# A change to a kernel

A Trainium2 kernel in raw Bass. Each change is traced through the code before it is run; then its result is given, and at the end why.

## The inputs

From the reference program:

~~~python
kernel_name = 'mk_lm_tower_d1_tok_ids768_r4_17db94'
~~~

The reference program's inputs, by name, type and shape:

~~~text
x: int32 [16, 512]
L0_tok_wte: float32 [50257, 192]
L0_tok_W_proj: float32 [512, 192]
L0_tok_ln_w: float32 [192]
L0_tok_ln_b: float32 [192]
L0_tok_W_val: float32 [512, 192]
L0_tok_W_out: float32 [192, 512]
L0_tok_trace0: float32 [8, 64, 64]
L0_attn_w_qkv: float32 [192, 576]
L0_attn_w_out: float32 [192, 192]
L0_ffn_w_fc: float32 [768, 192]
L0_ffn_b_fc: float32 [768]
L0_ffn_w_proj: float32 [192, 768]
L0_ffn_b_proj: float32 [192]
L0_ffn_alpha_e: float32 [3]
L0_ffn_alpha_r: float32 [3]
~~~

## The kernel

This version passes the check below. Parts that the changes do not touch are left out, as marked.

~~~python
from contextlib import ExitStack
import numpy as np
import concourse.bass as bass
from concourse import mybir
F32 = mybir.dt.float32
BF16 = mybir.dt.bfloat16
F32R = mybir.dt.float32r
I32 = mybir.dt.int32
ACT = mybir.ActivationFunctionType
ALU = mybir.AluOpType
AX_X = mybir.AxisListType.X
P = 128
B, S, D = 16, 512, 192
C = D // 2
CH = 8
TS = S // CH
LAG = 2
NG = TS // 4
NR = NG // 2
TH, TD = 8, 64
NH, HD = 12, 16
NT = S // P
HID, HC = 768, 6
EPS = 1e-5
DECAY = 0.99
UPDATE = 0.1 / (B * (S - LAG))
SCALE = float(D) ** -0.5
EMBED = [96, 144, 192]
RATIO = [2, 3, 4]
QPARTS = [0, 0, 1, 0, 1, 2]
KPARTS = [0, 1, 0, 2, 1, 0]
ST = 6 * HD
MAXIMA = NH * NT
STEPS = 24
LATE_MAX_AT = 0
H0_AT = (1, 2)
KEYS_AT = (3, 4)
NORM_AT = (5, 6)
PROJECT_AT = (8, 10, 11, 12)
LAST_SUMS_AT = 9
SUMS_AT = (13, 21)
HEADS_AT = (14, 15)
OUT_AT = (16, 19)
EARLY_MAX_AT = 17
VALUES_AT = (6, 10, 14, 18, 22)
LAST_VALUES_AT = 1
MAX_AT = [(int(s != KEYS_AT[0]), int(s in VALUES_AT + (LAST_VALUES_AT,)), int(s in VALUES_AT + (LAST_VALUES_AT,)),
           int(s in H0_AT + PROJECT_AT + OUT_AT), int(s in PROJECT_AT + (SUMS_AT[1] - 2,))) for s in range(STEPS)]
assert sum(sum(counts) for counts in MAX_AT) == MAXIMA
MAX_ALONE = [(0, 0, 0, 2, 2) if s in PROJECT_AT else (0, 0, 0, 0, 16 * (abs(s - EARLY_MAX_AT) == 1))
             for s in range(STEPS)]
LOTS = [(0, 8), (8, NH)]
W0_USES = [(0, 0), (1, 1), (2, 2), (3, 0), (4, 1)]
W0_PIECES = [(0, 0, 0, 0, 96), (0, 96, 1, 0, 32), (1, 0, 1, 32, 64), (1, 64, 0, 0, 64), (2, 0, 0, 64, 32),
             (2, 32, 1, 0, 96), (3, 0, 0, 0, 96), (3, 96, 1, 0, 32), (4, 0, 1, 32, 64)]
MIX_STEPS = 17 + 9 + 1
def wait(eng, sem, value):
    if not (isinstance(value, int) and value <= 0):
        eng.wait_ge(sem, value)
def wait_apart(eng, sem, value, passed):
    wait(eng, sem, value)
    if not isinstance(value, int):
        eng.sem_inc(passed, 1)
def tower(nc, ids, wte, wpT, wvT, wpN, woT, t0T, lnw, lnb, wqk, wout, w0T, bfc, w1T, bproj,
          al_e, al_r, out):
    lnx_d = nc.dram_tensor("lnx_d", [B, C, 2, S], F32).ap()
    parts_d = nc.dram_tensor("parts_d", [3, 4 * C, S], BF16).ap()
    h0_d = nc.dram_tensor("h0_d", [B, P, NT * D], F32).ap()
    y_d = nc.dram_tensor("y_d", [B, P, NT * D], F32).ap()
    with ExitStack() as top:
        places = {}
        def sb(name, shape, dt, ctx=top):
            places[name] = -(-nc.sbuf_base // 32) * 32
            return ctx.enter_context(nc.sbuf_tensor(name, shape, dt))
        def sem(name):
            return top.enter_context(nc.semaphore(name))
        ps = top.enter_context(nc.psum_tensor("ps", [P, 8, 512], F32))
        ident = sb("ident", [P, P], F32)
        M = sb("M", [C, 2, D], F32)
# ... lines 80 to 87 left out
        wout_s = sb("wout_s", [C, 2, D], F32)
        half = sb("half", [P, 8], F32)
        lnxb = sb("lnxb", [C, 2, S], F32)
        ae = sb("ae", [P, 3], F32)
        ar = sb("ar", [P, 3], F32)
# ... lines 93 to 96 left out
        ema = sb("ema", [C, 9], F32)
        c0 = sb("c0", [C, 2, HID], F32)
        c1 = sb("c1", [P, HC, D], F32)
        c0b = sb("c0b", [P, HC], F32)
        c1b = sb("c1b", [P, D], F32)
        wide = sb("wide", [P, 2 * B * S], F32)
        passed = sem("passed")
        d_const = sem("d_const")
        d_ffn = sem("d_ffn")
        g_const = sem("g_const")
        g_mask = sem("g_mask")
        d_al = sem("d_al")
        v_mix = sem("v_mix")
        v_wqk = sem("v_wqk")
        p_w0 = sem("p_w0")
        d_x = sem("d_x")
        d_lnx = [sem(f"d_lnx{k}") for k in range(4)]
        chain = [0]
        def step(dve, ins):
            chain[0] += 1
            ins.then_inc(v_mix, 1)
            dve.wait_ge(v_mix, chain[0])
        def mix_start(dve):
            dve.wait_ge(d_al, 32)
            dve.wait_ge(g_mask, 12)
            for i in range(3):
                step(dve, dve.tensor_scalar(a[:, 3 * i:3 * i + 3], ar[:, :], ae[:, i:i + 1], None, ALU.mult))
            step(dve, dve.memset(c0[:, :, :], 0.0))
            step(dve, dve.memset(c1[:, :, :], 0.0))
            step(dve, dve.memset(c0b[:, :], 0.0))
            step(dve, dve.memset(c1b[:, :], 0.0))
            step(dve, dve.tensor_scalar(ema[:, :], a[0:C, :], em[:, 0:1], None, ALU.mult))
            for ij in range(9):
                step(dve, dve.tensor_scalar(hma[:, ij, :], hm[:, ij, :], a[:, ij:ij + 1], None, ALU.mult))
        def mix(dve, ij):
            i, j = ij // 3, ij % 3
            e, h = EMBED[i], RATIO[j] * EMBED[i]
            dve.tensor_scalar(c0[:, 0, 0:h], c0[:, 0, 0:h], a[0:C, ij:ij + 1], None, ALU.add)
            if i:
                upper = a[0:C, ij:ij + 1] if i == 2 else ema[:, ij:ij + 1]
                dve.tensor_scalar(c0[:, 1, 0:h], c0[:, 1, 0:h], upper, None, ALU.add)
            for k in range((h + P - 1) // P):
                dve.tensor_scalar(c1[:, k, 0:e], c1[:, k, 0:e], hma[:, ij, k:k + 1], None, ALU.add)
            dve.tensor_tensor(c0b[:, :], c0b[:, :], hma[:, ij, :], ALU.add)
            step(dve, dve.tensor_scalar(c1b[:, 0:e], c1b[:, 0:e], a[:, ij:ij + 1], None, ALU.add))
        def mix_end(dve):
            dve.wait_ge(d_ffn, 16 * 4)
            dve.tensor_tensor(w0[:, :, :], w0[:, :, :], c0[:, :, :], ALU.mult)
            dve.tensor_tensor(w1[:, :, :], w1[:, :, :], c1[:, :, :], ALU.mult)
            dve.tensor_tensor(b0[:, :], b0[:, :], c0b[:, :], ALU.mult)
            step(dve, dve.tensor_tensor(b1[:, :], b1[:, :], c1b[:, :], ALU.mult))
        with ExitStack() as ph:
            tok = sb("tok", [P, TS + LAG, D], F32, ph)
            xn = sb("xn", [P, 2, 4, D + 2], F32, ph)
            idx = sb("idx", [P, TS], I32, ph)
            keeps = sb("keeps", [P, B], F32, ph)
            keep = sb("keep", [P, 1], F32, ph)
            st = sb("st", [P, 8, 6], F32, ph)
            mv = [sb(f"mv{k}", [P, 8, 2], F32, ph) for k in range(2)]
            ve = [sb(f"ve{k}", [P, 8], F32, ph) for k in range(2)]
            rstd = [sb(f"rstd{k}", [P, 8], F32, ph) for k in range(2)]
            zero = sb("zero", [P, D], F32, ph)
            wqk_s = sb("wqk_s", [C, 2, 2 * D], F32, ph)
            wp = sb("wp", [C + 1, 2, TH * TD], F32, ph)
            wv = sb("wv", [C, 2, TH * TD], F32, ph)
            wpn = sb("wpn", [2 * TD, TH // 2, D], F32, ph)
            wo = sb("wo", [TD, TH, D], F32, ph)
            t0 = sb("t0", [TD, TH, TD], F32, ph)
            lw = sb("lw", [C, 2], F32, ph)
            lb = sb("lb", [C, 2], F32, ph)
            bcol = sb("bcol", [C, 2, C + 1], F32, ph)
            G = sb("G", [C + 1, 2, D], F32, ph)
            U = sb("U", [C, 2, TH * TD], F32, ph)
            trace = sb("trace", [TD, TH, TD], F32, ph)
            X = sb("X", [2 * TD, TH // 2, D], F32, ph)
            gath = [sem(f"gath{k}") for k in range(4)]
            d_tail = sem("d_tail")
            d_idx = sem("d_idx")
            v_st = sem("v_st")
            v_ag = sem("v_ag")
            v_var = sem("v_var")
            p_rstd = sem("p_rstd")
            v_xn = sem("v_xn")
            t_tr = sem("t_tr")
            a_ln = sem("a_ln")
            t_G = sem("t_G")
            v_ch = sem("v_ch")
            v_bcol = sem("v_bcol")
            t_bw = sem("t_bw")
            v_wp = sem("v_wp")
            t_m = sem("t_m")
            c_m = sem("c_m")
            lnx = wide[0:C, :].rearrange("p (c n) -> p c n", c=2)
            tr = [[ps[0:C, 2 * k + c, :].rearrange("p (t q) -> p t q", t=4) for c in range(2)] for k in range(2)]
            G_ps = [ps[0:C, 4, 0:D], ps[0:C + 1, 5, 0:D]]
            trace_ps = ps[0:TD, 6, :].rearrange("p (h q) -> p h q", h=TH)
            X_ps = ps[:, 0:TH // 2, 0:D]
            M_ps = ps[0:C, 4:6, 0:D]
            def tile_of(t):
                return tok[:, bass.ds(t, 1), :].rearrange("p o f -> p (o f)")
            block = ph.enter_context(nc.Block())
            @block.sync
            def _(sp):
                sp.dma_start(idx[:, :], ids).then_inc(d_idx, 16)
                for to, of in ((lw[:, :], lnw), (lb[:, :], lnb), (wp[0:C, :, :], wpT), (wv[:, :, :], wvT),
                               (wpn[:, :, :], wpN), (wo[:, :, :], woT), (t0[:, :, :], t0T), (wqk_s[:, :, :], wqk),
                               (wout_s[:, :, :], wout)):
                    sp.dma_start(to, of).then_inc(d_const, 16)
                for to, of in ((w0[:, :, :], w0T), (w1[:, :, :], w1T), (b0[:, :], bfc),
                               (b1[:, :], bproj.to_broadcast([P, D]))):
                    sp.dma_start(to, of).then_inc(d_ffn, 16)
                sp.dma_start(ae[:, :], al_e.to_broadcast([P, 3])).then_inc(d_al, 16)
                sp.dma_start(ar[:, :], al_r.to_broadcast([P, 3])).then_inc(d_al, 16)
                sp.wait_ge(gath[0], 64)
                sp.dma_start(tok[0:P - 1, TS:TS + LAG, :], tok[1:P, 0:LAG, :]).then_inc(d_tail, 16)
                sp.dma_start(tok[P - 1:P, TS:TS + LAG, :], tok[0:1, 0:LAG, :]).then_inc(d_tail, 16)
                sp.wait_ge(a_ln, 2 * NG)
                for b in range(B):
                    if b == B // 2:
                        sp.wait_ge(d_lnx[0], 64)
                        sp.dma_start(lnxb[:, :, 1:S], lnx_d[0, :, :, 0:S - 1]).then_inc(d_x, 16)
                    sp.dma_start(lnx_d[b, :, :, :], lnx[:, :, b * S:(b + 1) * S]).then_inc(d_lnx[b // 4], 16)
            @block.gpsimd
            def _(pool):
                pool.wait_ge(d_idx, 16)
                def gather(t, done):
                    pool.indirect_dma_start(out=tok[:, t, :], out_offset=None, in_=wte,
                                            in_offset=bass.IndirectOffsetOnAxis(ap=idx[:, t:t + 1], axis=0)
                                            ).then_inc(done, 16)
                for t in range(12):
                    gather(t, gath[t // 4])
                pool.memset(half[:, :], -0.5).then_inc(g_const, 1)
                pool.memset(ident[:, :], 0.0).then_inc(g_const, 1)
                pool.memset(keeps[:, :], 1.0).then_inc(g_const, 1)
                pool.memset(lnxb[:, :, 0:1], 0.0).then_inc(g_const, 1)
                pool.wait_ge(g_const, 4)
                pool.affine_select(out=ident[:, :], in_=ident[:, :], compare_op=ALU.not_equal, fill=1.0,
                                   base=0, pattern=[[-1, P]], channel_multiplier=1).then_inc(g_const, 1)
                pool.affine_select(out=keeps[:, :], in_=keeps[:, :], compare_op=ALU.not_equal, fill=0.0,
                                   base=-(CH - 1), pattern=[[-CH, B]], channel_multiplier=1).then_inc(g_const, 1)
                for r in range(NR):
                    for g in (2 * r + 3, 2 * r + 4):
                        if g < NG:
                            wait(pool, gath[g % 4], 64 * (g // 4))
                            for t in range(4 * g, 4 * (g + 1)):
                                gather(t, gath[g % 4])
                        if g % 2:
                            pool.wait_ge(v_var, r + 1)
                            pool.tensor_tensor(rstd[r % 2][:, :], ve[r % 2][:, :], half[:, :],
                                               ALU.pow).then_inc(p_rstd, 1)
                pool.memset(hm[:, :, :], 1.0).then_inc(g_mask, 1)
                pool.wait_ge(g_mask, 1)
                pool.memset(em[:, :], 1.0).then_inc(g_mask, 1)
                pool.wait_ge(g_mask, 2)
                pool.affine_select(out=em[:, :], in_=em[:, :], compare_op=ALU.is_ge, fill=0.0,
                                   base=EMBED[1] - C - 1, pattern=[[0, 1]], channel_multiplier=-1).then_inc(g_mask, 1)
                for ij in range(9):
                    pool.wait_ge(g_mask, 3 + ij)
                    pool.affine_select(out=hm[:, ij, :], in_=hm[:, ij, :], compare_op=ALU.is_ge, fill=0.0,
                                       base=RATIO[ij % 3] * EMBED[ij // 3] - 1, pattern=[[-P, HC]],
                                       channel_multiplier=-1).then_inc(g_mask, 1)
            @block.scalar
            def _(act):
                act.wait_ge(d_const, 16 * 9)
                with act.Fori(0, NG // 2) as it:
                    for k in range(2):
                        g = 2 * it + k
                        act.wait_ge(t_tr, g + 1)
                        for c in range(2):
                            view = lnx[:, c, :].rearrange("p (q t) -> p t q", t=TS)
                            act.activation(view[:, bass.ds(4 * g, 4), :], tr[k][c], ACT.Identity,
                                           scale=lw[:, c:c + 1], bias=lb[:, c:c + 1]).then_inc(a_ln, 1)
                act.wait_ge(t_m, 1)
                for i in range(2):
                    act.copy(G[0:C + i, i, :], G_ps[i]).then_inc(c_m, 1)
                act.wait_ge(t_m, 2)
                for i in range(2):
                    act.copy(U[:, i, :], ps[0:C, i, :]).then_inc(c_m, 1)
                act.wait_ge(t_m, 4)
                act.copy(X[:, :, :], X_ps).then_inc(c_m, 1)
                act.wait_ge(t_m, 5)
                act.copy(M[:, :, :], M_ps).then_inc(c_m, 1)
            @block.vector
            def _(dve):
                dve.memset(xn[:, :, :, D:D + 1], 1.0).then_inc(v_ch, 1)
                dve.memset(zero[:, :], 0.0).then_inc(v_ch, 1)
                dve.memset(bcol[:, :, :], 0.0).then_inc(v_ch, 1)
                dve.wait_ge(v_ch, 3)
                dve.wait_ge(d_const, 16 * 9)
                dve.tensor_copy(bcol[:, :, C:C + 1], lb[:, :].rearrange("p (c o) -> p c o", o=1)).then_inc(v_bcol, 1)
                dve.wait_ge(t_bw, 1)
                for c in range(2):
                    dve.tensor_scalar(wp[0:C, c, :], wp[0:C, c, :], lw[:, c:c + 1], None, ALU.mult).then_inc(v_wp, 1)
                dve.tensor_copy(wp[C:C + 1, 1, :], ps[C:C + 1, 6, :]).then_inc(v_wp, 1)
                dve.tensor_scalar(t0[:, :, :], t0[:, :, :], DECAY, None, ALU.mult).then_inc(v_wp, 1)
                dve.tensor_copy(wqk_hi[:, :, :], wqk_s[:, :, :]).then_inc(v_wqk, 1)
                dve.wait_ge(v_wqk, 1)
                dve.tensor_tensor(wqk_lo[:, :, :], wqk_s[:, :, :], wqk_hi[:, :, :].bitcast(F32),
                                  ALU.subtract).then_inc(v_wqk, 1)
                def statistics(r, k, it, i):
                    wait(dve, gath[2 * k + i], 64 * (it + 1))
                    for j in range(4):
                        dve.bn_stats(st[:, 4 * i + j, :], tile_of(8 * r + 4 * i + j)).then_inc(v_st, 1)
                def variances(r, k):
                    wait_apart(dve, v_st, 8 * r + 8, passed)
                    wait_apart(dve, v_xn, 8 * (r - 1), passed)
                    for j in range(8):
                        dve.bn_aggr(mv[k][:, j, :], st[:, j, :]).then_inc(v_ag, 1)
                    dve.wait_ge(v_ag, 8 * r + 8)
                    dve.tensor_scalar(ve[k][:, :], mv[k][:, :, 1], EPS, None, ALU.add).then_inc(v_var, 1)
                def normalise(r, k):
                    dve.wait_ge(p_rstd, r + 1)
                    for i in range(2):
                        dve.wait_ge(t_G, 2 * r + i + 1)
                        for j in range(4):
                            m = 4 * i + j
                            dve.tensor_scalar(xn[:, i, j, 0:D], tile_of(8 * r + m), mv[k][:, m, 0:1],
                                              rstd[k][:, m:m + 1], ALU.subtract, ALU.mult).then_inc(v_xn, 1)
                def pair(r, k, k_next, it_next):
                    statistics(r + 1, k_next, it_next, 0)
                    normalise(r, k)
                    statistics(r + 1, k_next, it_next, 1)
                    variances(r + 1, k_next)
                for i in range(2):
                    statistics(0, 0, 0, i)
                variances(0, 0)
                pair(0, 0, 1, 0)
                pair(1, 1, 0, 1)
                with dve.Fori(1, NR // 2 - 1) as it:
                    pair(2 * it, 0, 1, it)
                    pair(2 * it + 1, 1, 0, it + 1)
                pair(NR - 2, 0, 1, NR // 2 - 1)
                dve.wait_ge(g_const, 6)
                dve.tensor_reduce(keep[:, :], keeps[:, :], AX_X, ALU.min).then_inc(v_ch, 1)
                dve.wait_ge(v_ch, 4)
                dve.wait_ge(d_tail, 32)
                dve.tensor_scalar(tok[:, TS:TS + LAG, :], tok[:, TS:TS + LAG, :], keep[:, 0:1], None,
                                  ALU.mult).then_inc(v_ag, 4)
                normalise(NR - 1, 1)
                mix_start(dve)
                dve.wait_ge(t_m, 3)
                dve.scalar_tensor_tensor(out=trace[:, :, :], in0=trace_ps, scalar=UPDATE, in1=t0[:, :, :],
                                         op0=ALU.mult, op1=ALU.add).then_inc(c_m, 1)
                for ij in range(3):
                    mix(dve, ij)
            @block.tensor
            def _(pe):
                pe.wait_ge(v_bcol, 1)
                for c in range(2):
                    last = pe.matmul(ps[0:C + 1, 6, :], bcol[:, c, :], wp[0:C, c, :], start=(c == 0), stop=(c == 1))
                last.then_inc(t_bw, 1)
                pe.matmul(G_ps[0], zero[:, 0:C], zero[:, :], start=True, stop=False).then_inc(t_G, 1)
                pe.matmul(G_ps[1], zero[:, 0:C + 1], zero[:, :], start=True, stop=False).then_inc(t_G, 1)
                pe.wait_ge(g_const, 5)
                def group(g, k):
                    pe.wait_ge(v_xn, 4 * g + 4)
                    wait(pe, a_ln, 2 * (g - 1))
                    for c in range(2):
                        for j in range(4):
                            last = pe.transpose(tr[k][c][:, j, :], xn[:, k, j, c * C:(c + 1) * C], ident[:, :])
                    last.then_inc(t_tr, 1)
                    pe.wait_ge(v_ag, 4 * (g + 2))
                    for j in range(4):
                        later = tile_of(4 * g + j + LAG)
                        pe.matmul(G_ps[0], xn[:, k, j, 0:C], later, start=False, stop=False)
                        last = pe.matmul(G_ps[1], xn[:, k, j, C:D + 1], later, start=False, stop=False)
                    last.then_inc(t_G, 1)
                group(0, 0)
                group(1, 1)
                with pe.Fori(1, NG // 2) as it:
                    group(2 * it, 0)
                    group(2 * it + 1, 1)
# ... lines 369 to 371 left out
                pe.wait_ge(v_wp, 4)
                pe.wait_ge(a_ln, 2 * NG)
                for i in range(2):
                    for c in range(2):
# ... lines 376 to 416 left out
        E = wide[:, 0:16 * S].rearrange("p (u j i n) -> p u j i n", u=2, j=4, i=2)
# ... lines 418 to 420 left out
        ROWS = ST + 2
# ... lines 422 to 427 left out
        t_h0, a_h0 = sem("t_h0"), sem("a_h0")
# ... lines 429 to 445 left out
        mb = ps[:, 7, :]
        def tiles(room, k):
            return room[:, k * NT * D:(k + 1) * NT * D].rearrange("p (t e) -> p t e", t=NT)
        hin, yin = [tiles(rest_room, 0), tiles(wide, 0)], [tiles(rest_room, 1), tiles(wide, 1)]
        hs, fz = [tiles(x_room, 0), tiles(wide, 20)], tiles(x_room, 1)
# ... lines 451 to 454 left out
        def over(name, shape, dt, at):
            return nc.alloc_sbuf_tensor_at(name, shape, dt, offset=at)
# ... lines 457 to 479 left out
        def load_sums(sp, n, k):
            wait(sp, f_h, n - 1)
            for to, of in ((hin[k], h0_d), (yin[k], y_d)):
                sp.dma_start(to.rearrange("p t e -> p (t e)"),
                             of[bass.ds(n, 1), :, :].rearrange("o p m -> (o p) m")).then_inc(f_ld[k], 16)
        def ffn_variances(dve, n, k):
            dve.wait_ge(f_ld[k], 16 * (n - k) + 32)
            wait(dve, f_hb, NT * (n - 1))
            wait(dve, f_z, NT * n)
            dve.tensor_tensor(hs[k], hin[k], yin[k], ALU.add).then_inc(f_h, 1)
            dve.wait_ge(f_h, n + 1)
            for t in range(NT):
                dve.bn_stats(st3[:, t, :], hs[k][:, t, :]).then_inc(f_st, 1)
            wait_apart(dve, f_st, NT * n + NT, passed)
            for t in range(NT):
                dve.bn_aggr(mv3[:, t, :], st3[:, t, :]).then_inc(f_ag, 1)
            dve.wait_ge(f_ag, NT * n + NT)
            dve.tensor_scalar(ve3[:, :], mv3[:, :, 1], EPS, None, ALU.add).then_inc(f_var, 1)
        def ffn_deviations(pool, n):
            pool.wait_ge(f_var, n + 1)
            pool.tensor_tensor(rstd3[:, :], ve3[:, :], half[:, 0:NT], ALU.pow).then_inc(f_rstd, 1)
        def ffn_normalise(dve, n, k):
            dve.wait_ge(f_rstd, n + 1)
            wait(dve, f_zt, 2 * n)
            for t in range(NT):
                dve.tensor_scalar(fz[:, t, :], hs[k][:, t, :], mv3[:, t, 0:1], rstd3[:, t:t + 1],
                                  ALU.subtract, ALU.mult).then_inc(f_z, 1)
        def ffn_transpose(pe, n, c):
            width = (P, D - P)[c]
# ... lines 509 to 529 left out
        def _(sp):
            def load_x(n):
                wait_apart(sp, t_h0, 2 * n, passed)
                sp.dma_start(lnxb[:, :, 1:S], lnx_d[bass.ds(n, 1), :, :, 0:S - 1].rearrange("o p c t -> (o p) c t")
                             ).then_inc(d_x, 16)
            def store_h0(n):
                wait_apart(sp, a_h0, 2 * n + 2, passed)
                sp.dma_start(h0_d[bass.ds(n, 1), :, :].rearrange("o p m -> (o p) m"),
                             h0[:, :, :].rearrange("p t e -> p (t e)")).then_inc(d_h0, 16)
            def store_part(n, r):
                for g in range(3):
                    wait_apart(sp, d_st[g], 192 * n, passed)
                sp.wait_ge((a_hi, v_mid, p_lo)[r], (4, 2, 2)[r] * (n + 1))
                sp.dma_start(parts_d[r, :, :].rearrange("(c p) t -> p c t", p=C),
                             part[r][:, :, :]).then_inc(d_pt[r], 16)
            def load_stacks(n, par, g, part_no):
                wait_apart(sp, d_pt[part_no], 16 * n + 16, passed)
                wait(sp, t_qk, STEPS * (n - 2) + 8 * (g + 1))
                for which, parts, stack in ((0, QPARTS, qs[par]), (1, KPARTS, ks[par])):
# ... lines 549 to 559 left out
            def store_y(n):
                wait_apart(sp, a_y, 2 * n + 2, passed)
                sp.dma_start(y_d[bass.ds(n, 1), :, :].rearrange("o p m -> (o p) m"),
                             y[:, :, :].rearrange("p t e -> p (t e)")).then_inc(d_y, 16)
            def sequence(b, par, ahead=True, first=False, front=True, last=False):
                load_max(b, par, 1)
                if front:
                    store_h0(b + 2)
                if ahead:
                    load_x(b + 3)
                if front:
                    store_part(b + 2, 0)
                    load_stacks(b + 2, par, 0, 0)
                if not last:
                    load_max(b + 1, 1 - par, 0)
                if front:
                    for r in (1, 2):
                        store_part(b + 2, r)
                    for r in (1, 2):
                        load_stacks(b + 2, par, 0, r)
                if not first:
                    store_y(b - 1)
                if front:
                    for g in (1, 2):
                        for r in range(3):
                            load_stacks(b + 2, par, g, r)
            store_h0(0)
            load_x(1)
            for r in range(3):
                store_part(0, r)
            for g in range(3):
                for r in range(3):
                    load_stacks(0, 0, g, r)
            store_h0(1)
            load_x(2)
            for r in range(3):
                store_part(1, r)
            for k in range(1, 4):
                sp.wait_ge(d_lnx[k], 64)
            for g in range(3):
                if g == 2:
                    load_max(0, 0, 0)
                for r in range(3):
                    load_stacks(1, 1, g, r)
            sequence(0, 0, first=True)
            sequence(1, 1)
            with sp.Fori(1, B // 2 - 2) as it:
                sequence(2 * it, 0)
                sequence(2 * it + 1, 1)
            sequence(B - 4, 0)
# ... lines 610 to 624 left out
        def _(pool):
            def norm(n):
                for i in range(2):
                    pool.wait_ge(v_v2, 2 * n + i + 1)
                    pool.tensor_tensor(rstd2[:, 2 * i:2 * i + 2], ve2[:, 2 * i:2 * i + 2], half[:, 0:2],
                                       ALU.pow).then_inc(p_r2, 1)
            def split(n):
                for w in range(2):
                    pool.wait_ge(a_hi, 4 * n + 2 * w + 2)
                    wait(pool, v_mid, 2 * n)
                    pool.tensor_tensor(rest[:, 2 * w:2 * w + 2, :], x[:, 2 * w:2 * w + 2, :],
                                       part[0][:, 2 * w:2 * w + 2, :], ALU.subtract).then_inc(p_rest, 1)
                for w in range(2):
                    pool.wait_ge(v_mid, 2 * n + w + 1)
                    wait(pool, d_pt[2], 16 * n)
                    pool.tensor_tensor(part[2][:, 2 * w:2 * w + 2, :], rest[:, 2 * w:2 * w + 2, :],
                                       part[1][:, 2 * w:2 * w + 2, :], ALU.subtract).then_inc(p_lo, 1)
            pool.memset(ks[0][ST:ROWS, :, :], 1.0).then_inc(g_ones, 1)
            for k in range(2):
                pool.wait_ge(g_ones, 1 + k)
                pool.memset(kaug[k][:, :, :, HD:2 * HD], 1.0).then_inc(g_ones, 1)
            pool.wait_ge(g_ones, 3)
            for n in range(2):
                norm(n)
                split(n)
            for k in range(4):
                pool.wait_ge(d_lnx[k], 64)
            pool.wait_ge(p_lo, 4)
            pool.memset(ks[1][ST:ROWS, :, :], 1.0).then_inc(g_ones, 1)
            pool.wait_ge(g_ones, 4)
            pool.wait_ge(v_mix, MIX_STEPS)
            pool.tensor_copy(w0_hi[:, :, :], w0[:, :, :]).then_inc(p_w0, 1)
            pool.wait_ge(p_w0, 1)
            pool.tensor_tensor(w0_lo[:, :, :], w0[:, :, :], w0_hi[:, :, :].bitcast(F32),
                               ALU.subtract).then_inc(p_w0, 1)
            norm(2)
            split(2)
            with pool.Fori(3, B) as n:
                norm(n)
                split(n)
            pool.wait_ge(t_qk, STEPS * (B - 1))
            pool.memset(w0c[P // 2:P, 4, :].bitcast(F32), 0.0).then_inc(p_w0c, 1)
            pool.wait_ge(p_w0c, 1)
            pool.tensor_copy(w1c[:, :, 0, :], w1[:, :, :]).then_inc(p_w1c, 1)
            pool.wait_ge(p_w1c, 1)
            pool.tensor_tensor(w1c[:, :, 1, :], w1[:, :, :], w1c[:, :, 0, :].bitcast(F32),
                               ALU.subtract).then_inc(p_w1c, 1)
            ffn_deviations(pool, 0)
        @block.scalar
        def _(act):
# ... lines 675 to 681 left out
            def zh_copy(n, c, bank=7):
                act.wait_ge(t_zt, 2 * n + c + 1)
                wait(act, t_pr, 4 * n)
                act.copy(zT_hi[:, c, :], ps[0:C, bank, :]).then_inc(a_zh, 1)
# ... lines 686 to 719 left out
            def sequence(b, par, main=True, first=False, front=True, last=False):
                for s in range(STEPS):
                    if main:
                        exp(b, s)
                        if s in (VALUES_AT[1], VALUES_AT[3]):
                            o_copy(b, s // 8 - 1)
                    if s == LAST_VALUES_AT and not first:
                        o_copy(b - 1, 2)
                    if s in H0_AT and front:
                        h0_copy(b + 2, H0_AT.index(s))
                    if s in KEYS_AT and not last:
                        k_copy(b + 1, 1 - par, KEYS_AT.index(s))
                    if s in NORM_AT and front:
                        zh_copy(b + 2, NORM_AT.index(s))
                    if s in PROJECT_AT and front:
                        x_copy(b + 2, PROJECT_AT.index(s))
                    if s in HEADS_AT and not first:
                        aT_copy(b - 1, HEADS_AT.index(s))
                    if s in OUT_AT and not first:
                        y_copy(b - 1, OUT_AT.index(s))
# ... lines 740 to 746 left out
            for k in range(4):
                act.wait_ge(d_lnx[k], 64)
            sequence(0, 0, first=True)
            sequence(1, 1)
# ... lines 751 to 766 left out
        def _(dve):
            def norm(n, i):
                dve.wait_ge(a_h0, 2 * n + i + 1)
                for t in (2 * i, 2 * i + 1):
                    dve.bn_stats(st2[:, t, :], h0[:, t, :]).then_inc(v_s2, 1)
                wait_apart(dve, v_s2, NT * n + 2 * i + 2, passed)
                for t in (2 * i, 2 * i + 1):
                    dve.bn_aggr(mv2[:, t, :], st2[:, t, :]).then_inc(v_a2, 1)
                dve.wait_ge(v_a2, NT * n + 2 * i + 2)
                dve.tensor_scalar(ve2[:, 2 * i:2 * i + 2], mv2[:, 2 * i:2 * i + 2, 1], EPS, None,
                                  ALU.add).then_inc(v_v2, 1)
            def normalise(n, i):
                dve.wait_ge(p_r2, 2 * n + i + 1)
                if i == 0:
                    wait(dve, t_zt, 2 * n)
                    wait(dve, d_y, 16 * (n - 3))
                for t in (2 * i, 2 * i + 1):
                    dve.tensor_scalar(z[:, t, :], h0[:, t, :], mv2[:, t, 0:1], rstd2[:, t:t + 1],
                                      ALU.subtract, ALU.mult).then_inc(v_z, 1)
            def z_low(n, c, bank=7):
                dve.wait_ge(a_zh, 2 * n + c + 1)
                dve.tensor_tensor(zT_lo[:, c, :], ps[0:C, bank, :], zT_hi[:, c, :].bitcast(F32),
                                  ALU.subtract).then_inc(v_zl, 1)
            def middle(n, w):
                dve.wait_ge(p_rest, 2 * n + w + 1)
                wait(dve, d_pt[1], 16 * n)
                dve.tensor_copy(part[1][:, 2 * w:2 * w + 2, :], rest[:, 2 * w:2 * w + 2, :]).then_inc(v_mid, 1)
            def maxima(n, k):
                dve.wait_ge(t_mx, MAXIMA * n + k + 1)
                if k % (8 * NT) == 0:
                    wait(dve, t_mt, 2 * n - 1 + k // (8 * NT))
                dve.tensor_reduce(mx[:, k % NT, k // NT:k // NT + 1], ps[:, 4 + k % 2, :], AX_X,
                                  ALU.max).then_inc(v_mx, 1)
            def max_rows(n, lot):
                rows, heads = mrow[lot], LOTS[lot][1] - LOTS[lot][0]
                dve.wait_ge(t_mt, 2 * n + lot + 1)
                wait(dve, d_m[lot], 32 * n)
                dve.tensor_scalar(rows[:, 0, :], mb[0:heads, :], -1.0, None, ALU.mult).then_inc(v_mh, 1)
                dve.wait_ge(v_mh, 2 * n + lot + 1)
                dve.scalar_tensor_tensor(out=rows[:, 1, :], in0=mb[0:heads, :], scalar=-1.0, in1=rows[:, 0, :],
                                         op0=ALU.mult, op1=ALU.subtract).then_inc(v_m, 1)
            def weigh(n, par, g):
                heads = mb[:, :].rearrange("p (t h c) -> p t h c", t=NT, h=4)
# ... lines 810 to 813 left out
                dve.tensor_tensor(at[par][:, :, 64 * g:64 * (g + 1)].rearrange("p t (h d) -> p t h d", h=4),
                                  heads[:, :, :, 0:HD], recip[:, :, :, :].to_broadcast([P, NT, 4, HD]),
                                  ALU.mult).then_inc(v_nm, 1)
            def sequence(b, par, main=True, first=False, front=True, last=False):
                k = 0
                for s in range(STEPS):
                    counts = (MAX_AT if main else MAX_ALONE)[s]
                    for place in range(5):
                        if place == 3 and s == H0_AT[1] and front:
                            norm(b + 2, 0)
                        if place == 4:
                            if s == LATE_MAX_AT and main:
                                max_rows(b, 1)
                            if s == H0_AT[1] + 1 and front:
                                norm(b + 2, 1)
                                if not main:
                                    mix_end(dve)
                                normalise(b + 2, 0)
                                normalise(b + 2, 1)
                            if s in NORM_AT and front:
                                z_low(b + 2, NORM_AT.index(s))
                            if s == LAST_SUMS_AT and not first:
                                weigh(b - 1, 1 - par, 2)
                            if s in (PROJECT_AT[1] + 2, PROJECT_AT[3] + 3) and front:
                                middle(b + 2, (s - PROJECT_AT[1]) // 3)
                            if s in SUMS_AT and main:
                                weigh(b, par, SUMS_AT.index(s))
                            if s == EARLY_MAX_AT and not last:
                                max_rows(b + 1, 0)
                        if not last:
                            for _ in range(counts[place]):
                                maxima(b + 1, k)
                                k += 1
            for ij in range(3, 5):
                mix(dve, ij)
            for i in range(2):
                norm(0, i)
            for i in range(2):
                normalise(0, i)
            for c in range(2):
                z_low(0, c, bank=6 + c)
            for ij in range(5, 8):
                mix(dve, ij)
            middle(0, 0)
            mix(dve, 8)
            middle(0, 1)
            sequence(-1, 1, main=False, first=True)
            sequence(0, 0, first=True)
            sequence(1, 1)
            with dve.Fori(1, B // 2 - 2) as it:
                sequence(2 * it, 0)
                sequence(2 * it + 1, 1)
            sequence(B - 4, 0)
            sequence(B - 3, 1)
            sequence(B - 2, 0, front=False)
            sequence(B - 1, 1, front=False, last=True)
            dve.wait_ge(t_kt, 2 * B)
            ffn_variances(dve, 0, 0)
            ffn_normalise(dve, 0, 0)
            weigh(B - 1, 1, 2)
            ffn_low(dve, 0, 0)
        @block.tensor
        def _(pe):
            def h0_tiles(n, i, t, bank=7):
                if i == 0 and t == 0:
                    pe.wait_ge(d_x, 16 * n + 16)
                for c in range(2):
                    last = pe.matmul(ps[:, bank, t * D:(t + 1) * D],
                                     lnxb[:, c, (2 * i + t) * P:(2 * i + t + 1) * P], M[:, c, :],
                                     start=(c == 0), stop=(c == 1))
                if t == 1:
# ... lines 885 to 1095 left out
        def _(sp):
            def store(n, k):
                wait_apart(sp, f_res, NT * n + NT, passed)
                sp.dma_start(out[bass.ds(n, 1), :, :].rearrange("o (t p) e -> p (o t) e", p=P),
                             res[k][:, :, :]).then_inc(f_out[k], 16)
            load_sums(sp, 1, 1)
            load_sums(sp, 2, 0)
            load_sums(sp, 3, 1)
            store(0, 0)
            with sp.Fori(0, B // 2 - 2) as it:
                for k in range(2):
                    load_sums(sp, 2 * it + k + 4, k)
                    store(2 * it + k + 1, 1 - k)
            store(B - 3, 1)
            store(B - 2, 0)
            store(B - 1, 1)
            for k in range(2):
                sp.wait_ge(f_out[k], 16 * (B // 2))
        @block.gpsimd
        def _(pool):
            def residual(n, k):
                wait(pool, f_res, NT * (n - 1))
                for t in range(NT):
                    pool.tensor_tensor(hb[k][:, t, :], hs[k][:, t, :], b1[:, :], ALU.add).then_inc(f_hb, 1)
            def low_act(n, k, m):
                pool.wait_ge(f_act, 2 * (HC * n + m) + 2)
                if m == 0:
                    wait(pool, f_dn, NT * (n - 1))
                pool.tensor_tensor(act_lo[k][:, m, :], act_s[k][:, m, :], act_hi[k][:, m, :].bitcast(F32),
                                   ALU.subtract).then_inc(f_lo, 1)
            def sequence(n, k, ahead=2):
                if ahead > 1:
                    ffn_deviations(pool, n + 2)
                for m in range(HC):
                    low_act(n, k, m)
                if ahead > 0:
                    residual(n + 1, 1 - k)
            residual(0, 0)
            ffn_deviations(pool, 1)
            sequence(0, 0)
            sequence(1, 1)
            with pool.Fori(1, B // 2 - 1) as it:
                sequence(2 * it, 0)
                sequence(2 * it + 1, 1)
            sequence(B - 2, 0, ahead=1)
            sequence(B - 1, 1, ahead=0)
        @block.scalar
        def _(act):
            def gelu(n, k, m):
                act.wait_ge(f_up, HC * n + m + 1)
                if m == 0:
                    wait(act, f_lo, HC * (n - 1))
                bank = ps[:, (2 * k + m) % 4, :]
                act.activation(act_s[k][:, m, :], bank, ACT.Gelu_apprx_tanh, bias=b0[:, m:m + 1]).then_inc(f_act, 1)
                if m == 0:
                    wait(act, f_dn, NT * (n - 1))
                act.activation(act_hi[k][:, m, :], bank, ACT.Gelu_apprx_tanh, bias=b0[:, m:m + 1]).then_inc(f_act, 1)
            def sequence(n, k, last=False):
                for m in range(HC):
                    if m == HC - 1 and not last:
                        for c in range(2):
                            ffn_high(act, n + 1, 1 - k, c)
                    gelu(n, k, m)
            sequence(0, 0)
            sequence(1, 1)
            with act.Fori(1, B // 2 - 1) as it:
                sequence(2 * it, 0)
                sequence(2 * it + 1, 1)
            sequence(B - 2, 0)
            sequence(B - 1, 1, last=True)
        @block.vector
        def _(dve):
            def result(n, k, t):
                dve.wait_ge(f_dn, NT * n + t + 1)
                if t == 0:
                    dve.wait_ge(f_hb, NT * n + NT)
                    wait(dve, f_out[k], 8 * (n - k))
                dve.tensor_tensor(res[k][:, t, :], ps[:, 6 + t % 2, 0:D], hb[k][:, t, :], ALU.add).then_inc(f_half, 1)
                dve.wait_ge(f_half, NT * n + t + 1)
                dve.tensor_tensor(res[k][:, t, :], ps[:, 6 + t % 2, D:2 * D], res[k][:, t, :], ALU.add).then_inc(f_res, 1)
            def sequence(n, k, first=False, norms=True):
                if norms:
                    ffn_variances(dve, n + 2, k)
                if not first:
                    result(n - 1, 1 - k, 0)
                ffn_low(dve, n + 1, 1 - k)
                if not first:
                    for t in range(1, NT):
                        result(n - 1, 1 - k, t)
                if norms:
                    ffn_normalise(dve, n + 2, k)
            ffn_variances(dve, 1, 1)
            ffn_normalise(dve, 1, 1)
            sequence(0, 0, first=True)
            sequence(1, 1)
            with dve.Fori(1, B // 2 - 1) as it:
                sequence(2 * it, 0)
                sequence(2 * it + 1, 1)
            sequence(B - 2, 0, norms=False)
            for n, k in ((B - 2, 0), (B - 1, 1)):
                for t in range(NT):
                    result(n, k, t)
        @block.tensor
        def _(pe):
            def up(n, k, m):
                if m == 0:
                    pe.wait_ge(f_zl, 3 * n + 3)
                wait(pe, f_act, 2 * (HC * n + m - 3))
                for j, (w, z_part) in enumerate(W0_USES):
                    last = pe.matmul(ps[:, (2 * k + m) % 4, :], w0c[:, w, m * P:(m + 1) * P], zc[k][:, z_part, :],
                                     start=(j == 0), stop=(j == len(W0_USES) - 1))
                last.then_inc(f_up, 1)
            def down(n, k, t):
                wait(pe, f_res, NT * n + t - 1)
                bank = ps[:, 6 + t % 2, 0:2 * D]
                for m in range(HC):
                    if t == 0:
                        pe.wait_ge(f_lo, HC * n + m + 1)
                    pe.matmul(bank, act_hi[k][:, m, t * P:(t + 1) * P],
                              w1c[:, m, :, :].rearrange("p a e -> p (a e)"), start=(m == 0), stop=False)
                    last = pe.matmul(bank[:, 0:D], act_lo[k][:, m, t * P:(t + 1) * P], w1c[:, m, 0, :],
                                     start=False, stop=(m == HC - 1))
                last.then_inc(f_dn, 1)
            def sequence(n, k, first=False, last=False):
                for m in range(HC):
                    if m == HC - 1 and not last:
                        for c in range(2):
                            ffn_transpose(pe, n + 1, c)
                    up(n, k, m)
                if not first:
                    for t in range(NT):
                        down(n - 1, 1 - k, t)
            pe.wait_ge(d_w0c, 16 * len(W0_PIECES))
            pe.wait_ge(p_w1c, 2)
            sequence(0, 0, first=True)
            sequence(1, 1)
            with pe.Fori(1, B // 2 - 1) as it:
                sequence(2 * it, 0)
                sequence(2 * it + 1, 1)
            sequence(B - 2, 0)
            sequence(B - 1, 1, last=True)
            for t in range(NT):
                down(B - 1, 1, t)
def layouts(x, wte, W_proj, ln_w, ln_b, W_val, W_out, trace0, w_qkv, w_out, w_fc, b_fc, w_proj, b_proj, ae, ar):
    chunks = lambda w: np.ascontiguousarray(w.reshape(2, C, -1).transpose(1, 0, 2))
    return {
        "ids": x.reshape(B * CH, TS), "wte": wte,
        "wpT": chunks(W_proj.T), "wvT": chunks(W_val.T),
        "wpN": np.ascontiguousarray(W_proj.reshape(TH // 2, 2 * TD, D).transpose(1, 0, 2)),
# ... lines 1245 to 1252 left out
_INS = ['x', 'L0_tok_wte', 'L0_tok_W_proj', 'L0_tok_ln_w', 'L0_tok_ln_b', 'L0_tok_W_val', 'L0_tok_W_out',
        'L0_tok_trace0', 'L0_attn_w_qkv', 'L0_attn_w_out', 'L0_ffn_w_fc', 'L0_ffn_b_fc', 'L0_ffn_w_proj',
        'L0_ffn_b_proj', 'L0_ffn_alpha_e', 'L0_ffn_alpha_r']
def kernel(**inputs):
# ... lines 1257 to 1260 left out
    ins = {k: nc.dram_tensor(k, v.shape, mybir.dt.from_np(v.dtype), kind="ExternalInput").ap()
           for k, v in arrays.items()}
    out = nc.dram_tensor("out", (B, S, D), F32, kind="ExternalOutput").ap()
# ... lines 1264 to 1267 left out
~~~

## The check

Each version is built for the chip and then run in the instruction-level simulator with its race detector on. The run must end, and the outputs must be finite and agree with the reference within bounds. A version can fail by a data race, a semaphore race, a deadlock, NaN or inf, wrong values, a read of memory that it has not written, or a refusal by the build. The simulator fills memory that was never written with NaN and refuses most reads of bytes that still belong to an earlier tile.

## Change 1, to the kernel above

~~~diff
--- before.py
+++ after.py
@@ -54,6 +54,9 @@
 W0_PIECES = [(0, 0, 0, 0, 96), (0, 96, 1, 0, 32), (1, 0, 1, 32, 64), (1, 64, 0, 0, 64), (2, 0, 0, 64, 32),
              (2, 32, 1, 0, 96), (3, 0, 0, 0, 96), (3, 96, 1, 0, 32), (4, 0, 1, 32, 64)]
 MIX_STEPS = 17 + 9 + 1
+RSQRT_SEED = 0x5F3759DF
+NEWTON = 3
+RSQRT_STEPS = 1 + 3 * NEWTON
 def wait(eng, sem, value):
     if not (isinstance(value, int) and value <= 0):
         eng.wait_ge(sem, value)
@@ -116,15 +119,14 @@
             chain[0] += 1
             ins.then_inc(v_mix, 1)
             dve.wait_ge(v_mix, chain[0])
+        def mix_rooms(dve):
+            for room in (c0[:, :, :], c1[:, :, :], c0b[:, :], c1b[:, :]):
+                step(dve, dve.memset(room, 0.0))
         def mix_start(dve):
             dve.wait_ge(d_al, 32)
-            dve.wait_ge(g_mask, 12)
             for i in range(3):
                 step(dve, dve.tensor_scalar(a[:, 3 * i:3 * i + 3], ar[:, :], ae[:, i:i + 1], None, ALU.mult))
-            step(dve, dve.memset(c0[:, :, :], 0.0))
-            step(dve, dve.memset(c1[:, :, :], 0.0))
-            step(dve, dve.memset(c0b[:, :], 0.0))
-            step(dve, dve.memset(c1b[:, :], 0.0))
+            dve.wait_ge(g_mask, 12)
             step(dve, dve.tensor_scalar(ema[:, :], a[0:C, :], em[:, 0:1], None, ALU.mult))
             for ij in range(9):
                 step(dve, dve.tensor_scalar(hma[:, ij, :], hm[:, ij, :], a[:, ij:ij + 1], None, ALU.mult))
@@ -155,6 +157,7 @@
             mv = [sb(f"mv{k}", [P, 8, 2], F32, ph) for k in range(2)]
             ve = [sb(f"ve{k}", [P, 8], F32, ph) for k in range(2)]
             rstd = [sb(f"rstd{k}", [P, 8], F32, ph) for k in range(2)]
+            newt = sb("newt", [P, 8], F32, ph)
             zero = sb("zero", [P, D], F32, ph)
             wqk_s = sb("wqk_s", [C, 2, 2 * D], F32, ph)
             wp = sb("wp", [C + 1, 2, TH * TD], F32, ph)
@@ -175,7 +178,7 @@
             v_st = sem("v_st")
             v_ag = sem("v_ag")
             v_var = sem("v_var")
-            p_rstd = sem("p_rstd")
+            v_rs = sem("v_rs")
             v_xn = sem("v_xn")
             t_tr = sem("t_tr")
             a_ln = sem("a_ln")
@@ -211,39 +214,27 @@
                 sp.dma_start(tok[0:P - 1, TS:TS + LAG, :], tok[1:P, 0:LAG, :]).then_inc(d_tail, 16)
                 sp.dma_start(tok[P - 1:P, TS:TS + LAG, :], tok[0:1, 0:LAG, :]).then_inc(d_tail, 16)
                 sp.wait_ge(a_ln, 2 * NG)
-                for b in range(B):
-                    if b == B // 2:
-                        sp.wait_ge(d_lnx[0], 64)
-                        sp.dma_start(lnxb[:, :, 1:S], lnx_d[0, :, :, 0:S - 1]).then_inc(d_x, 16)
+                sp.dma_start(lnxb[:, :, 1:S], lnx[:, :, 0:S - 1]).then_inc(d_x, 16)
+                for b in range(B // 2):
                     sp.dma_start(lnx_d[b, :, :, :], lnx[:, :, b * S:(b + 1) * S]).then_inc(d_lnx[b // 4], 16)
             @block.gpsimd
             def _(pool):
-                pool.wait_ge(d_idx, 16)
-                def gather(t, done):
-                    pool.indirect_dma_start(out=tok[:, t, :], out_offset=None, in_=wte,
-                                            in_offset=bass.IndirectOffsetOnAxis(ap=idx[:, t:t + 1], axis=0)
-                                            ).then_inc(done, 16)
-                for t in range(12):
-                    gather(t, gath[t // 4])
-                pool.memset(half[:, :], -0.5).then_inc(g_const, 1)
                 pool.memset(ident[:, :], 0.0).then_inc(g_const, 1)
                 pool.memset(keeps[:, :], 1.0).then_inc(g_const, 1)
+                pool.memset(half[:, :], -0.5).then_inc(g_const, 1)
                 pool.memset(lnxb[:, :, 0:1], 0.0).then_inc(g_const, 1)
                 pool.wait_ge(g_const, 4)
                 pool.affine_select(out=ident[:, :], in_=ident[:, :], compare_op=ALU.not_equal, fill=1.0,
                                    base=0, pattern=[[-1, P]], channel_multiplier=1).then_inc(g_const, 1)
                 pool.affine_select(out=keeps[:, :], in_=keeps[:, :], compare_op=ALU.not_equal, fill=0.0,
                                    base=-(CH - 1), pattern=[[-CH, B]], channel_multiplier=1).then_inc(g_const, 1)
-                for r in range(NR):
-                    for g in (2 * r + 3, 2 * r + 4):
-                        if g < NG:
-                            wait(pool, gath[g % 4], 64 * (g // 4))
-                            for t in range(4 * g, 4 * (g + 1)):
-                                gather(t, gath[g % 4])
-                        if g % 2:
-                            pool.wait_ge(v_var, r + 1)
-                            pool.tensor_tensor(rstd[r % 2][:, :], ve[r % 2][:, :], half[:, :],
-                                               ALU.pow).then_inc(p_rstd, 1)
+                pool.wait_ge(d_idx, 16)
+                for t in range(TS):
+                    if t % 4 == 0:
+                        wait(pool, gath[t // 4 % 4], 64 * (t // 16))
+                    pool.indirect_dma_start(out=tok[:, t, :], out_offset=None, in_=wte,
+                                            in_offset=bass.IndirectOffsetOnAxis(ap=idx[:, t:t + 1], axis=0)
+                                            ).then_inc(gath[t // 4 % 4], 16)
                 pool.memset(hm[:, :, :], 1.0).then_inc(g_mask, 1)
                 pool.wait_ge(g_mask, 1)
                 pool.memset(em[:, :], 1.0).then_inc(g_mask, 1)
@@ -255,6 +246,9 @@
                     pool.affine_select(out=hm[:, ij, :], in_=hm[:, ij, :], compare_op=ALU.is_ge, fill=0.0,
                                        base=RATIO[ij % 3] * EMBED[ij // 3] - 1, pattern=[[-P, HC]],
                                        channel_multiplier=-1).then_inc(g_mask, 1)
+                pool.wait_ge(a_ln, 2 * NG)
+                for b in range(B // 2, B):
+                    pool.dma_start(lnx_d[b, :, :, :], lnx[:, :, b * S:(b + 1) * S]).then_inc(d_lnx[b // 4], 16)
             @block.scalar
             def _(act):
                 act.wait_ge(d_const, 16 * 9)
@@ -281,6 +275,7 @@
                 dve.memset(xn[:, :, :, D:D + 1], 1.0).then_inc(v_ch, 1)
                 dve.memset(zero[:, :], 0.0).then_inc(v_ch, 1)
                 dve.memset(bcol[:, :, :], 0.0).then_inc(v_ch, 1)
+                mix_rooms(dve)
                 dve.wait_ge(v_ch, 3)
                 dve.wait_ge(d_const, 16 * 9)
                 dve.tensor_copy(bcol[:, :, C:C + 1], lb[:, :].rearrange("p (c o) -> p c o", o=1)).then_inc(v_bcol, 1)
@@ -304,8 +299,22 @@
                         dve.bn_aggr(mv[k][:, j, :], st[:, j, :]).then_inc(v_ag, 1)
                     dve.wait_ge(v_ag, 8 * r + 8)
                     dve.tensor_scalar(ve[k][:, :], mv[k][:, :, 1], EPS, None, ALU.add).then_inc(v_var, 1)
+                def deviations(r, k):
+                    y = rstd[k]
+                    dve.wait_ge(v_var, r + 1)
+                    dve.tensor_scalar(y[:, :].bitcast(I32), ve[k][:, :].bitcast(I32), -0.5, float(RSQRT_SEED),
+                                      ALU.mult, ALU.add).then_inc(v_rs, 1)
+                    for i in range(NEWTON):
+                        dve.wait_ge(v_rs, RSQRT_STEPS * r + 3 * i + 1)
+                        dve.tensor_tensor(newt[:, :], y[:, :], y[:, :], ALU.mult).then_inc(v_rs, 1)
+                        dve.wait_ge(v_rs, RSQRT_STEPS * r + 3 * i + 2)
+                        dve.scalar_tensor_tensor(out=newt[:, :], in0=newt[:, :], scalar=-0.5, in1=ve[k][:, :],
+                                                 op0=ALU.mult, op1=ALU.mult).then_inc(v_rs, 1)
+                        dve.wait_ge(v_rs, RSQRT_STEPS * r + 3 * i + 3)
+                        dve.scalar_tensor_tensor(out=y[:, :], in0=newt[:, :], scalar=1.5, in1=y[:, :],
+                                                 op0=ALU.add, op1=ALU.mult).then_inc(v_rs, 1)
                 def normalise(r, k):
-                    dve.wait_ge(p_rstd, r + 1)
+                    wait_apart(dve, v_rs, RSQRT_STEPS * (r + 1), passed)
                     for i in range(2):
                         dve.wait_ge(t_G, 2 * r + i + 1)
                         for j in range(4):
@@ -317,9 +326,11 @@
                     normalise(r, k)
                     statistics(r + 1, k_next, it_next, 1)
                     variances(r + 1, k_next)
+                    deviations(r + 1, k_next)
                 for i in range(2):
                     statistics(0, 0, 0, i)
                 variances(0, 0)
+                deviations(0, 0)
                 pair(0, 0, 1, 0)
                 pair(1, 1, 0, 1)
                 with dve.Fori(1, NR // 2 - 1) as it:
@@ -334,10 +345,12 @@
                                   ALU.mult).then_inc(v_ag, 4)
                 normalise(NR - 1, 1)
                 mix_start(dve)
+                for ij in range(4):
+                    mix(dve, ij)
                 dve.wait_ge(t_m, 3)
                 dve.scalar_tensor_tensor(out=trace[:, :, :], in0=trace_ps, scalar=UPDATE, in1=t0[:, :, :],
                                          op0=ALU.mult, op1=ALU.add).then_inc(c_m, 1)
-                for ij in range(3):
+                for ij in range(4, 9):
                     mix(dve, ij)
             @block.tensor
             def _(pe):
@@ -844,18 +857,13 @@
                             for _ in range(counts[place]):
                                 maxima(b + 1, k)
                                 k += 1
-            for ij in range(3, 5):
-                mix(dve, ij)
             for i in range(2):
                 norm(0, i)
             for i in range(2):
                 normalise(0, i)
             for c in range(2):
                 z_low(0, c, bank=6 + c)
-            for ij in range(5, 8):
-                mix(dve, ij)
             middle(0, 0)
-            mix(dve, 8)
             middle(0, 1)
             sequence(-1, 1, main=False, first=True)
             sequence(0, 0, first=True)
~~~

### Trace

1. The diff in order.
 - Constants: RSQRT_SEED, NEWTON = 3, RSQRT_STEPS = 10.
 - `mix_start` loses four memsets, which go to `mix_rooms`. The `g_mask` wait moves below the `a` products.
 - New buffer `newt` [P, 8]. `p_rstd` becomes `v_rs`.
 - Sync: the `lnxb` load for sequence 0 reads SBUF `lnx` instead of `lnx_d[0]`. The loop stores b = 0..7 only, and `sp.wait_ge(d_lnx[0], 64)` is gone.
 - Gpsimd: constants come first, then all 64 gathers in one loop, and no pow. At its end it stores lnx_d 8..15 on `d_lnx[2]` and `d_lnx[3]`.
 - Vector: `mix_rooms` early, `deviations` after `variances`, a new wait in `normalise`. All nine `mix` calls are in the first block and none are left in the second.

2. Does the `v_mix` count still fit? Four steps in `mix_rooms` and 3 + 1 + 9 = 13 in `mix_start` make 17. Nine mixes and one `mix_end` bring 27, and MIX_STEPS = 17 + 9 + 1 = 27. `chain` numbers the steps in code order, and no `step` sits inside a Fori. `mix` reads `hma` and `ema`, which are written after `g_mask` 12, and c0/c1/c0b/c1b, zeroed under stepped waits. Closed.

3. Gathers. For t = 16, `wait(pool, gath[0], 64)`; for t = 60, gath[3] at 64*3 = 192. The old code used group g with gath[g % 4] and 64*(g // 4), and t // 4 = g gives the same numbers. Each group of four on a semaphore starts only after its predecessor is complete, so the DVE waits of 64*(it + 1) cannot be filled by a later group. `d_idx` is waited on before the first gather. Closed.

4. Deviations, arithmetic. Bits of ve are read as I32, converted to fp32, multiplied by -0.5 and added to 0x5F3759DF; the int32 output is y's bit pattern. The Trainium skill says integers are exact only below 2^24, so rounding costs around 64 units of the bit pattern, small for a seed. For ve = 1: 0x5F3759DF - 0x1FC00000 = 0x3F7759DF, about 0.966. Newton: newt = y*y, newt = -0.5*newt*ve, y = (newt + 1.5)*y. Three rounds take about 3e-2 to 2e-3 to 5e-6 to fp32 rounding. All operands are in SBUF on VectorE, and both inputs of each instruction start at partition 0. Values hold.

5. Deviations, semaphores. r = 0: the seed gives 1, then waits 1, 2, 3, then 4, 5, 6, then 7, 8, 9, and the last result reaches 10. `normalise(0)` waits for 10. r = 1: waits begin at 11 after 10 + 1. r = 15: `normalise` waits for 160. Reuse of `newt`: `normalise(r)` waits 10*(r + 1) before `deviations(r + 1)` is issued. Reuse of `rstd[k]` and `mv[k]`: `variances(r + 1)` waits `v_xn` at 8*r, which covers `normalise(r - 1)`, their last reader. `ve[k]` was last read by `deviations(r - 1)`, finished before that `normalise`. No gap.

6. Can the engines lock? Pool's gathers need only `d_idx` and `gath`. DVE needs `gath`, its own counts and `t_G`. PE needs `v_xn`, `a_ln`, `v_ag`. Pool's last wait, `a_ln` at 2*NG = 32, comes after all it must supply (`g_mask` 12 included). `g_const` reaches 6 as before. No cycle.

7. The direct `lnxb` load. Both views are [C, 2, 511], after `a_ln` 32. Could `wide` be overwritten while it reads? `h0_tiles(0)` waits `d_x` 16 and `t_h0` follows from it. `store_h0(0)` waits for `a_h0`. The sync engine's own later loads into `wide` come after that. Act's printed waits before `sequence(0, 0)` cover the stores. h0_copy is partly left out. This read itself looks covered.

8. The removed wait. `sp.wait_ge(d_lnx[0], 64)` stood before the load of lnx_d[0], but it also ordered everything later on the sync engine after the stores of lnx_d[0..3]. What on sync still depends on it? The second block begins `store_h0(0)`, `load_x(1)`, and `load_x(1)` is
 `sp.dma_start(lnxb[:, :, 1:S], lnx_d[bass.ds(n, 1), :, :, 0:S - 1]...)`
 preceded only by `wait_apart(sp, t_h0, 2 * n, passed)`, here value 2. It reads lnx_d[1], which the first block wrote with increments on `d_lnx[0]`.

9. Does some other route carry that completion? Candidates:
 - `t_h0` 2 comes from PE after `d_x` 16. `d_x` used to be raised by a DMA issued after `d_lnx[0]` 64; now that DMA is issued before any store, so it carries nothing.
 - `a_h0` 2 comes from act's copies of h0(0). Act's `d_lnx` waits stand right before `sequence(0, 0)`, and lines 740 to 746 are left out.
 - Pool's `d_lnx` waits come after `norm`/`split` for n = 0 and 1, and its part in `store_part` is later than `load_x(1)`.
 - Sync's own loop is `for k in range(1, 4)`, without a wait on `d_lnx[0]`, and it stands after `load_x(1)` and `load_x(2)`.
 None closes it.

10. Does the common queue order the pair? The Trainium skill's DMA page ("Two DMAs through the same engine are not ordered") states that a DMA reading bytes which an earlier DMA writes can see stale data even on one engine and queue, and that the completion semaphore is the ordering available. A block's end is not a wait on DMA completion by any printed line; the kernel itself waits `d_lnx[k]` explicitly in the second block. So lnx_d[1] is written and read with nothing between.

11. A further place to check: `load_x(2)` reads lnx_d[2], again before any `d_lnx[0]` wait. `load_stacks(1, 1, ...)` writes into `wide`, which stores 0..3 read, after sync's waits on `d_lnx[1..3]`; lines of `load_stacks` are left out.

12. Weighing. The arithmetic, the counts and the gather order hold. The fault is the lost wait on `d_lnx[0]`: first met at `load_x(1)`, a DRAM read of lnx_d[1] unordered with its store. In time the store has probably landed by then, so values may be right, but a race detector works from ordering. The forecast is a data race, with some doubt for the left-out act and PE lines that might carry the order.

Verdict before the run: it fails with a data race (chance of passing: 10 in 100).

### Result

The version failed with a data race.

~~~text
RaceCondition: Single-core race (core 0)
READ(lnx_d) without proper synchronization with prior op WRITE(lnx_d) that updates d_lnx0 to 32, but this READ only waited on d_lnx0 >= 0. Both are SDMA packets (numbered per (queue, engine) ring, over the whole run, in the order their producers registered them): prior is packets on HWDGE queue of SP (qSPDynamicHW) engines 0,1,2,3,4,5,6,7,8,9,10,11,12,13,14,15 (#20 on engine 0); current is packets on HWDGE queue of SP (qSPDynamicHW) engines 0,1,2,3,4,5,6,7,8,9,10,11,12,13,14,15 (#28 on engine 0): same ring (engine 0), but no packet from #20 up to (not including) #28 carries DMB, and a bit on t [cut]
Prior Instruction I-74 :  SP DMACopy out=[dt.float32@lnx_d_set+98304:[[512, 192], [1, 1], [1, 512]]] in=[dt.float32@wide_set+512:[[16384, 96], [8192, 2], [1, 512]]] queue=qSPDynamicHW mode=Copy oob_is_err=True cce_op=AluOpType.bypass single_packet=False ant_dge_precooked=False  update:S[d_lnx0]+=16
Current Instruction I-1362 :  SP DMACopy wait:S[t_h0]>=2 out=[dt.float32@lnxb_set+1:[[1024, 96], [512, 2], [1, 511]]] in=[dt.float32@lnx_d_set+98304:[[512, 192], [1, 1], [1, 511]]] queue=qSPDynamicHW mode=Copy oob_is_err=True cce_op=AluOpType.bypass single_packet=False ant_dge_precooked=False  update:S[d_x]+=16
~~~

## Trying a fix

Steps 8 and 9 found it: WRITE I-74 stores `lnx_d[1]` and takes `d_lnx0` to 32; READ I-1362 is `load_x(1)`, waiting only `t_h0` 2, hence `d_lnx0 >= 0`. The message is cut. One wait for 64 before `load_x(1)` also covers step 11's places.

~~~diff
--- before.py
+++ after.py
@@ -598,4 +598,5 @@
                             load_stacks(b + 2, par, g, r)
             store_h0(0)
+            sp.wait_ge(d_lnx[0], 64)
             load_x(1)
             for r in range(3):
~~~

Stores 0 to 3 raise `d_lnx[0]` to exactly 64 and need only `a_ln`, so the wait must be met and adds no cycle. It precedes every reload and the later stack loads on SP. The remaining risk is another engine that writes `wide` in a left-out line and used to inherit this order through `d_x`, or a fault in the new square root. Both look unlikely beside the closed race. Chance of passing: 85 in 100.

The patched version passed the check.

The run confirms that one wait for 64 before `load_x(1)` clears the reported race, and that no other fault the check can find lay behind it; the patched version was not run on a chip. The patch cures the fault. It gives up only the overlap of stores 0 to 3 with `load_x(1)` and the SP work behind it. The direct `lnxb` load and the Pool stores stay, and no other printed place needs mending.

## Why change 1 failed

The rule is in the Trainium skill's DMA page: a DMA that reads bytes which an earlier DMA writes can see stale data even on one engine and queue, and the completion semaphore is the ordering available. Before the change, `sp.wait_ge(d_lnx[0], 64)` at `b == B // 2` gave it: it sat there for the old load of `lnx_d[0]`, and held every later SP DMA behind stores 0 to 3. A chip is exposed to stale data as well. The intervening work makes it likely rare (not run).

The trace in hindsight. The forecast was right, for the true cause. Step 8 decided it; steps 9 and 10 ruled out the other printed orderings.

Step 5 has one false number: "r = 15: `normalise` waits for 160". NR = NG // 2 = 8, so the last r is 7 and the wait is 80.

Steps 7, 9 and 11 leaned partly on left-out lines. The message's `d_lnx0 >= 0` settles step 9's doubt that act or PE might carry the order. The patched version orders step 11's `load_x(2)`, and any overwrite of `wide` by `load_stacks(1, 1, ...)` too, through the one wait. The read of `lnx_d[3]` has no gap even in the failing version: `store_h0(2)` stands before `load_x(3)` and waits for `a_h0` 6, which act reaches only in `sequence(0, 0)`, after its own waits on all four `d_lnx`.

To carry over. When a change reroutes one DMA and drops the wait before it, list every later access that relied on the wait, on the issuing engine and on the engines that inherit its order through semaphores. For each range that the earlier DMAs may still be writing or reading, in DRAM or SBUF, find what orders its next conflicting use. For a read of bytes that an earlier DMA wrote, a wait on its full completion count, direct or inherited, does that.
